# A change to a kernel

A Trainium2 kernel in raw Bass. Each change is traced through the code before it is run; then its result is given, and at the end why.

## The inputs

The reference program's inputs, by name, type and shape:

~~~text
x: float32 [1, 2048, 256]
ctx_1024: float32 [1, 1601, 256]
_lenS2: int32 [1]
L0_xattn_ln_g: float32 [256]
L0_xattn_ln_b: float32 [256]
L0_xattn_Wq: float32 [256, 1024]
L0_xattn_bq: float32 [1024]
L0_xattn_Wk: float32 [256, 1024]
L0_xattn_bk: float32 [1024]
L0_xattn_Wv: float32 [256, 1024]
L0_xattn_bv: float32 [1024]
L0_xattn_Wo: float32 [1024, 256]
L0_xattn_bo: float32 [256]
L0_ffn_gate_w: float32 [8, 256]
L0_ffn_w1: float32 [8, 512, 256]
L0_ffn_w2: float32 [8, 256, 512]
L0_ffn_w3: float32 [8, 512, 256]
~~~

## The kernel

This version passes the check below. Parts that the changes do not touch are left out, as marked.

~~~python
from contextlib import ExitStack
import concourse.bass as bass
from concourse import mybir
P = 128
F32 = mybir.dt.float32
BF16 = mybir.dt.bfloat16
I32 = mybir.dt.int32
U32 = mybir.dt.uint32
ALU = mybir.AluOpType
ACT = mybir.ActivationFunctionType
AX_X = mybir.AxisListType.X
S, D, H, HD = 2048, 256, 16, 64
L = 1601
E, FF = 8, 512
EPS = 1e-5
MASKED = -1000.0
DT = D // P
KT = -(-L // P)
LP = KT * P
ST = S // P
PAIRS = H // 2
QC = 512
CH = S // QC
QT = QC // P
VW = 2 * HD + 1
BLOCKS = 2 * CH
LAG = 2
PRING = 4
QK_UNITS = 8
FT = FF // P
WC = 2 * DT * FF + FT * D
MT = (2 * S + E * (P - 1)) // P
# ... lines 33 to 38 stand in the diff
class Plan:
    def __init__(self, kt):
        self.kt = kt
        self.gsize = [2] * (kt // 2) + [1] * (kt % 2)
# ... lines 43 to 83 left out
    def unit_block(self, u):
        kind, c = divmod(u, 4)
        n = (QC, self.kc)[kind]
        return kind, slice(c * n, (c + 1) * n), n
def for_key_count(engine, length, program):
    count = engine.value_load(length)
    def choose(plans):
        if len(plans) == 1:
            program(Plan(plans[0]))
            return
        with engine.If(count <= plans[0] * P):
            program(Plan(plans[0]))
        with engine.Else():
            choose(plans[1:])
    choose(KEY_TILES)
def need(eng, sem, index, per, count, least=0):
# ... lines 100 to 107 left out
def expert_space(we):
    words, views, at = we[:].rearrange("p e c -> p (e c)"), {}, 0
    for name, d, n, dt in (("XH", DT, S, BF16), ("XL", DT, S, BF16), ("CHI", DT, LP, BF16), ("CLO", DT, LP, BF16),
# ... lines 111 to 113 left out
                           ("w32", 3 * DT, P, F32), ("w_hi", 3 * DT, P, BF16), ("w_lo", 3 * DT, P, BF16),
                           ("wo32", H * HD // P, D, F32)):
# ... lines 116 to 123 left out
def half(w, n):
    return w[:, n // 2, (n % 2) * HALF:(n % 2 + 1) * HALF]
def build(nc, x, ctx_in, length, g, b, w_pairs, b_pairs, bv_cols, wo, bo, gate, w_exp, rope, keypos, consts, out):
    o_dram = nc.dram_tensor("attention_out", [S, H * HD], F32, kind="Internal").ap()
    x_slots = nc.dram_tensor("expert_inputs", [SLOT_ROWS, RW], F32, kind="Internal").ap()
    with ExitStack() as whole:
        def sem(name):
            return whole.enter_context(nc.semaphore(name))
        def maker(stack):
            def sb(name, shape, dt=F32):
                return stack.enter_context(nc.sbuf_tensor(name, shape, dt))
# ... lines 135 to 137 left out
        sb, _ = maker(whole)
        cst = sb("cst", [P, 2 * P + KT + E + E * E + ST + MT])
# ... lines 140 to 143 left out
        wo_hi = sb("wo_hi", [P, H * HD // P, D], BF16)
        wo_lo = sb("wo_lo", [P, H * HD // P, D], BF16)
        bias_rows = sb("bias_rows", [P, D], BF16)
        ones_b = sb("ones_b", [P, P], BF16)
        before_b = sb("before_b", [P, P], BF16)
        region = sb("region", [P, E])
        we = sb("we", [P, E, WC])
        we_pairs = we[:].rearrange("p e c -> p (e c)").bitcast(BF16).rearrange("p (e c h) -> p e c h", e=E, h=2)
        we_lo, we_hi = we_pairs[:, :, :, 0], we_pairs[:, :, :, 1]
        we_loaded = [sem(f"we_loaded{e}") for e in range(E)]
        early = expert_space(we)
        ident = cst[:, 0:P]
        rank8 = cst[:, P + KT:P + KT + 8]
        with ExitStack() as upto_attend:
# ... lines 158 to 161 left out
            w32, w_hi, w_lo = (early[k].rearrange("p (k d) n -> p k d n", d=DT) for k in ("w32", "w_hi", "w_lo"))
# ... lines 163 to 168 left out
def prepare(nc, sem, maker, have):
# ... lines 170 to 174 left out
    bias_rows, ones_b, before_b, region, rank8 = (have[k] for k in ("bias_rows", "ones_b", "before_b", "region", "rank8"))
# ... lines 176 to 180 left out
    NT = KT + ST
    with ExitStack() as ctx:
        sb, pb = maker(ctx)
        Z = sb("Z", [P, NT, D])
# ... lines 185 to 188 left out
        gb = sb("gb", [P, 2, DT])
        b_valid = sb("b_valid", [P, DT, LP])
# ... lines 191 to 201 left out
        key0 = sb("key0", [P, DT])
        from_key0 = sb("from_key0", [P, DT])
# ... lines 204 to 206 left out
        bo_b = sb("bo_b", [P, D])
# ... lines 208 to 235 left out
        turns = [(CHI, CLO, d, t, min(4, KT - t), 0) for t in range(0, KT, 4) for d in range(DT)]
        turns += [(XH, XL, d, t, min(4, ST - t), KT) for t in range(0, ST, 4) for d in range(DT)]
        C_TURNS = sum(at == 0 for *_, at in turns)
        with nc.Block() as block:
# ... lines 240 to 253 left out
            def _(act):
# ... lines 255 to 286 left out
                for d in range(DT):
# ... lines 288 to 298 left out
            def _(dve):
# ... lines 300 to 304 left out
                def moments_of(r):
                    mine = [(n, t, z) for n, (rr, t, z) in enumerate(groups) if rr == r]
                    for n, t, z in mine:
# ... lines 308 to 311 left out
                    for n, t, z in mine:
# ... lines 313 to 320 left out
                def normalise(r):
                    for n, (rr, t, z) in enumerate(groups):
                        if rr == r:
                            for j in range(t, z):
                                ins = dve.tensor_scalar(Z[:, j, :], Z[:, j, :], mv[:, n, j - t, 0:1], rstd[:, n, j - t:j - t + 1],
                                                        ALU.subtract, ALU.mult)
                            ins.then_inc(x_normed, 1)
                def scale(n):
# ... lines 329 to 332 left out
                    dve.scalar_tensor_tensor(out=T32[:, n % NS, 0:k * P], in0=tp[n % NB][:, 0:k, :].rearrange("p k c -> p (k c)"),
                                             scalar=gb[:, 0, d:d + 1], in1=b_valid[:, d, t * P:(t + k) * P],
                                             op0=ALU.mult, op1=ALU.add).then_inc(scaled, 1)
                def low(n):
                    hi, lo, d, t, k, at = turns[n]
                    dve.wait_ge(hi_made, n + 1)
                    dve.tensor_tensor(lo[:, d, t * P:(t + k) * P], T32[:, n % NS, 0:k * P],
                                      hi[:, d, t * P:(t + k) * P], ALU.subtract).then_inc(lo_made, 1)
# ... lines 341 to 352 left out
                gs = slice(0, C_GROUPS)
# ... lines 354 to 360 left out
                dve.wait_ge(turned, DT)
                for d in range(DT):
                    dve.tensor_scalar(key0[:, d:d + 1], tp[d][:, 0, 0:1], gb[:, 0, d:d + 1], gb[:, 1, d:d + 1],
                                      ALU.mult, ALU.add).then_inc(key0_made, 1)
                dve.wait_ge(key0_made, DT)
                dve.tensor_tensor(from_key0[:], gb[:, 1, :], key0[:], ALU.subtract).then_inc(from_key0_made, 1)
                reciprocals(1)
                normalise(1)
                dve.wait_ge(b_valid_made, DT)
# ... lines 370 to 380 left out
                dve.tensor_tensor(ropek[:, 0, :], ropek[:, 0, :], invalid[:], ALU.add)
# ... lines 382 to 385 left out
                dve.tensor_tensor(bo_b[:], bias_bank[:, 0:D], bo_b[:], ALU.add).then_inc(bias_made, 1)
# ... lines 387 to 389 left out
                dve.scalar_tensor_tensor(out=bias_rows[P // 2:P, :], in0=bo_b[P // 2:P, :], scalar=2.0 / P, in1=bias_rows[P // 2:P, :],
                                         op0=ALU.mult, op1=ALU.subtract)
            @block.gpsimd
            def _(pool):
                pool.memset(zeros[:, 0:D], 0.0)
                pool.memset(zeros[:].bitcast(I32)[:, D:D + 1], S)
                pool.memset(zeros[:, D + 1:D + 2], 0.0)
# ... lines 397 to 400 left out
                pool.tensor_tensor(w_lo[:], w32[:], w_hi[:], ALU.subtract).then_inc(w_lo_made, 1)
# ... lines 402 to 425 left out
def attend(nc, sem, maker, have):
# ... lines 427 to 433 left out
    x_slots, zeros, zeroed = (have[k] for k in ("x_slots", "zeros", "zeroed"))
    w_exp, we, we_loaded, early = (have[k] for k in ("w_exp", "we", "we_loaded", "early"))
    with ExitStack() as ctx:
        sb, pb = maker(ctx)
# ... lines 438 to 495 left out
        with nc.Block() as block:
            @block.tensor
            def _(pe):
                def program(pl):
# ... lines 500 to 573 left out
                    def slot(p, s, last):
# ... lines 575 to 586 left out
                    def pair(p, last):
                        for s in range(LAG, BLOCKS * pl.groups + LAG):
                            slot(p, s, last)
# ... lines 590 to 601 left out
                    for s in range(LAG):
                        slot(0, s, False)
# ... lines 604 to 606 left out
            def _(act):
                def program(pl):
                    def load_weights(pair, least=0):
                        need(act, w_lo_made, pair, 1, 0, least)
                        act.dma_start(w32[:], w_pairs[bass.ds(pair, 1)].rearrange("a p k c n -> p (a k) c n")).then_inc(w_loaded, 16)
                        need(act, cos_done, pair, QK_UNITS, 0, least)
                        act.dma_start(bqk[:], b_pairs[bass.ds(pair, 1)].rearrange("a p k -> p (a k)")).then_inc(w_loaded, 16)
# ... lines 614 to 661 left out
                    def slot(p, s, last):
# ... lines 663 to 669 left out
                    def pair(p, last):
                        for s in range(LAG, BLOCKS * pl.groups + LAG):
                            slot(p, s, last)
# ... lines 673 to 690 left out
                    for s in range(LAG):
                        slot(0, s, False)
# ... lines 693 to 695 left out
            def _(dve):
                def program(pl):
                    def cosines(pair, u, least=0):
# ... lines 699 to 702 left out
                        dve.scalar_tensor_tensor(out=by_cos[:, u % 2, 0:n], in0=pj[:, 0:n], scalar=bqk[:, kind:kind + 1],
                                                 in1=(ropeq, ropek)[kind][:, 0, cols], op0=ALU.add, op1=ALU.mult).then_inc(cos_done, 1)
                    def turn_q(pair, u, least=0):
# ... lines 706 to 709 left out
                        dve.tensor_tensor(turned[:, u % 2, 0:n], by_cos[:, u % 2, 0:n], by_sin[:, 0:n], ALU.add).then_inc(q_turned, 1)
                    def v_lo(pair, v, least=0):
                        ts = pl.v_tiles(v)
                        need(dve, v_hi_made, pair, pl.v_units, v + 1, least)
                        for a in range(2):
                            ins = dve.tensor_tensor(next_v[:, a, ts[0]:ts[-1] + 1, 0:HD],
                                                    pj[:, 0:len(ts) * P].rearrange("p (t c) -> p t c", c=P)[:, :, a * HD:(a + 1) * HD],
                                                    next_v[:, a, ts[0]:ts[-1] + 1, HD:2 * HD], ALU.subtract)
# ... lines 718 to 726 left out
                    def low(p, s):
                        g = pl.gsize[s % pl.groups]
                        need(dve, exp_done, p, BLOCKS * pl.kt, pl.tiles_of(s)[-1][0] + 1 + 2)
                        dve.tensor_tensor(prob_lo[:, s % PRING, 0:g, :], prob[:, s % PRING, 0:g, :],
                                          hi_half(prob[:, s % PRING, 0:g, :])[:, :, 1::2], ALU.subtract).then_inc(lo_dve, 1)
# ... lines 732 to 734 left out
                    def slot(p, s, last):
# ... lines 736 to 745 left out
                    def pair(p, last):
                        for s in range(LAG, BLOCKS * pl.groups + LAG):
                            slot(p, s, last)
# ... lines 749 to 774 left out
                    for s in range(LAG):
                        slot(0, s, False)
# ... lines 777 to 779 left out
            def _(pool):
                def program(pl):
                    def split_weights(pair, least=0):
                        need(pool, w_hi_made, pair, 1, 1, least)
                        pool.tensor_tensor(w_lo[:], w32[:], w_hi[:], ALU.subtract).then_inc(w_lo_made, 1)
# ... lines 785 to 789 left out
                    def turn_k(pair, u, least=0):
# ... lines 791 to 795 left out
                        pool.tensor_tensor(turned[:, u % 2, 0:n], by_cos[:, u % 2, 0:n], by_sin[:, 0:n], ALU.add).then_inc(k_turned, 1)
                    def qk_lo(pair, u, least=0):
                        kind, cols, n = pl.unit_block(u)
                        need(pool, qk_hi_made, pair, QK_UNITS, u + 1, least)
                        pool.tensor_tensor(next_lo[kind][:, cols], turned[:, u % 2, 0:n], next_hi[kind][:, cols],
                                          ALU.subtract).then_inc(qk_lo_made, 1)
                    def low(p, s):
                        g = pl.gsize[s % pl.groups]
                        need(pool, exp_done, p, BLOCKS * pl.kt, pl.tiles_of(s)[-1][0] + 1 + 2)
                        pool.tensor_tensor(prob_lo[:, s % PRING, 0:g, :], prob[:, s % PRING, 0:g, :],
                                           hi_half(prob[:, s % PRING, 0:g, :])[:, :, 1::2], ALU.subtract).then_inc(lo_pool, 1)
# ... lines 807 to 813 left out
                    def output(p, i):
                        need(pool, rden_made, p, BLOCKS, i + 1)
                        need(pool, o_stored[i % 2], p, 16 * BLOCKS // 2, 16 * (i // 2 + 1))
                        pool.tensor_tensor(o_out[:, i % 2, :, :], o_raw[:, i % 2, :, 0:HD], rden[:, i % 2, :].unsqueeze(2).to_broadcast([P, QT, HD]),
                                           ALU.mult).then_inc(o_made, 1)
                    def slot(p, s, last):
# ... lines 820 to 824 left out
                    def pair(p, last):
                        for s in range(LAG, BLOCKS * pl.groups + LAG):
                            slot(p, s, last)
# ... lines 828 to 843 left out
                    pool.tensor_tensor(wo_lo[:], wo32[:], wo_hi[:], ALU.subtract)
                    for s in range(LAG):
                        slot(0, s, False)
# ... lines 847 to 849 left out
            def _(sp):
                def program(pl):
                    def load_expert(e):
# ... lines 853 to 860 left out
                        sp.dma_start(we[:, e, :], w_exp[e]).then_inc(we_loaded[e], 16)
# ... lines 862 to 868 left out
                    def load_q(pair, a):
                        need(sp, qk_lo_made, pair, QK_UNITS, 4, 0 if isinstance(pair, int) else 1)
                        r = slice(a * HD, (a + 1) * HD)
# ... lines 872 to 874 left out
                    def load_k(pair, a):
                        need(sp, qk_lo_made, pair, QK_UNITS, 8, 0 if isinstance(pair, int) else 1)
                        n = pl.kt * P
                        r = slice(a * HD, (a + 1) * HD)
# ... lines 879 to 884 left out
                    def clear(p, k):
                        n = p * PAIR_CLEARS + k
                        if k < PAIR_CLEARS and n < CLEARS:
                            sp.dma_start(x_slots[n * P:(n + 1) * P, :], zeros[:]).then_inc(zeroed, 16)
                    def store(p, i):
# ... lines 890 to 892 left out
                        sp.dma_start(rows[:, :, bass.ds(p * P + a * HD, HD)], o_out[:, i % 2, :, :]).then_inc(o_stored[i % 2], 16)
# ... lines 894 to 932 left out
def experts(nc, sem, maker, have):
    x, gate, o_dram, out, wo_hi, wo_lo = (have[k] for k in ("x", "gate", "o_dram", "out", "wo_hi", "wo_lo"))
    bias_rows, ones_b, before_b, region = (have[k] for k in ("bias_rows", "ones_b", "before_b", "region"))
    ident, ident_b, eps_col, rank8, cst, x_slots, zeroed = (have[k] for k in (
        "ident", "ident_b", "eps_col", "rank8", "cst", "x_slots", "zeroed"))
    we, we_hi, we_lo, we_loaded = (have[k] for k in ("we", "we_hi", "we_lo", "we_loaded"))
    with ExitStack() as both:
        sb, _ = maker(both)
# ... lines 941 to 960 stand in the diff
        owner_f = sb("owner_f", [1, 2, MT])
        owner = sb("owner", [1, MT], I32)
        scatter_f = sb("scatter_f", [1, 2, MT])
        scatters = sb("scatters", [1, MT], I32)
        row_f = sb("row_f", [1, 3, MT])
# ... lines 966 to 972 stand in the diff
    x, gate, o_dram, ident, eps_col, x1, yrows, logits, cst, out, x1_stored = (have[k] for k in (
        "x", "gate", "o_dram", "ident", "eps_col", "x1", "yrows", "logits", "cst", "out", "x1_stored"))
    rank8, x_slots, zeroed = (have[k] for k in ("rank8", "x_slots", "zeroed"))
    g8, pick, top, ew, chosen, before_b, ones_b, region, count, filled, tiles, tri = (have[k] for k in (
        "g8", "pick", "top", "ew", "chosen", "before_b", "ones_b", "region", "count", "filled", "tiles", "tri"))
    slot_of, slot_f, slot, first_low, ew_part, high_weight, ended, skipped, owner_f, owner = (have[k] for k in (
        "slot_of", "slot_f", "slot", "first_low", "ew_part", "high_weight", "ended", "skipped", "owner_f", "owner"))
    scatter_f, scatters, row_f, tile_row = (have[k] for k in ("scatter_f", "scatters", "row_f", "tile_row"))
    high_weighted, high_weights_set, scattered_low, scattered_high, owner_made = (have[k] for k in (
        "high_weighted", "high_weights_set", "scattered_low", "scattered_high", "owner_made"))
    at = P + KT + E
    experts_before = cst[:, at + P:at + P + E * E]
    multiples = cst[:, at + P + E * E:at + P + E * E + ST]
    tile_numbers = cst[:, at + P + E * E + ST:at + P + E * E + ST + MT]
    first_row, partition = multiples, cst[:, P:P + 1]
    row_weights = yrows[:, :, D + 1]
    we, we_hi, we_lo, we_loaded = (have[k] for k in ("we", "we_hi", "we_lo", "we_loaded"))
    wo_hi, wo_lo, bias_rows = (have[k] for k in ("wo_hi", "wo_lo", "bias_rows"))
    J = H * HD // P
    out, yrows, we, we_hi, we_lo, we_loaded = (have[k] for k in ("out", "yrows", "we", "we_hi", "we_lo", "we_loaded"))
    ident_b, x_slots, x1_stored = (have[k] for k in ("ident_b", "x_slots", "x1_stored"))
    slot, high_weight, owner, scatters, tile_row = (have[k] for k in ("slot", "high_weight", "owner", "scatters", "tile_row"))
    high_weighted, high_weights_set, scattered_low, scattered_high, owner_made = (have[k] for k in (
        "high_weighted", "high_weights_set", "scattered_low", "scattered_high", "owner_made"))
    W3, W2 = DT * FF, 2 * DT * FF
    TURN = 6
    with ExitStack() as ctx:
        sb, pb = maker(ctx)
# ... lines 1001 to 1004 left out
        gate_sb = sb("gate_sb", [P, DT, E])
# ... lines 1006 to 1011 left out
        YF = sb("YF", [P, 2, DT, P])
        ot = [pb(f"ot{i}", [P, 2, 4, P]) for i in range(2)]
        wp = [pb(f"wp{i}", [P, 512]) for i in range(2)]
        yt = pb("yt", [P, 4, P])
        gp = pb("gp", [P, 512])
        o_loaded = [sem(f"o_loaded{i}") for i in range(OB)]
        x_in_loaded = [sem(f"x_in_loaded{c}") for c in range(CH)]
        gate_loaded = sem("gate_loaded")
        ids_made, shift_made = sem("ids_made"), sem("shift2_made")
        ot_ready, oh_made, ol_made = sem("ot_ready"), sem("oh_made"), sem("ol_made")
        wp_ready, x1_made, st_made, mv_made, sd_made, rs_made, nm_made = (sem(n) for n in (
            "wp_ready", "x1_made", "st_made", "mv_made", "sd_made", "rs_made", "nm_made"))
# ... lines 1024 to 1033 stand in the diff
        x_lo = sb("x_lo", [P, 2, D], BF16)
        hid_hi = sb("hid_hi", [P, 2, FF], BF16)
        xT = sb("xT", [P, 2, 2, DT, P], BF16)
        act_s = sb("act_s", [P, 2, FF])
        hid = sb("hid", [P, 2, FF])
        hid_lo = sb("hid_lo", [P, 2, FF], BF16)
        hT = sb("hT", [P, 2, 2, FT, P], BF16)
        y_out = sb("y_out", [P, TURN, D])
        banks = [ot[i][:, k].rearrange("p n c -> p (n c)") for i in range(2) for k in range(2)]
        p1, p3 = banks[0], banks[1]
        pxt = banks[2].bitcast(BF16)[:, 0:2 * D].rearrange("p (h d c) -> p h d c", h=2, d=DT)
        pht = [bank.bitcast(BF16).rearrange("p (h f c) -> p h f c", h=2, f=FT) for bank in (banks[3], wp[1][:])]
        py = [yt[:].rearrange("p n c -> p (n c)"), gp[:]]
        rows_placed = sem("rows_placed")
        load_turn = sem("load_turn")
        x_tile = [sem(f"x_tile{i}") for i in range(TURN)]
        hid_hi_made = sem("hid_hi_made")
        x_hi_made, x_lo_made, xt_ready, xt_made = sem("x_hi_made"), sem("x_lo_made"), sem("xt_ready"), sem("xt_made")
        up1_ready, up3_ready = sem("up1_ready"), sem("up3_ready")
        silu_made = sem("silu_made")
        hid_made = sem("hid_made")
# ... lines 1055 to 1060 left out
        row_weights = yrows[:, :, D + 1]
        def body(program, engine):
            program(0, range(1, MT), True)
        with nc.Block() as block:
            @block.sync
            def _(sp):
                for t in range(ST):
# ... lines 1068 to 1070 left out
                for c in range(CH):
                    sp.wait_ge(x1_made, QT * (c + 1))
                    sp.dma_start(out[0, c * QC:(c + 1) * QC, :].rearrange("(t p) d -> p t d", p=P),
                                 x1[:, c * QT:(c + 1) * QT, :]).then_inc(x1_stored, 16)
                def load(i, q=0):
# ... lines 1076 to 1079 left out
                    row = sp.value_load(tile_row[0:1, bass.ds(q * TURN + i, 1)], min_val=0, max_val=E * S)
                    sp.wait_ge(rows_placed, sp.value_load(scatters[0:1, bass.ds(q * TURN + i, 1)], min_val=1, max_val=2))
                    sp.dma_start(x_in[:, i % TURN, :], x_slots[bass.ds(row, P), :]).then_inc(x_tile[i % TURN], 16)
                def turn(q, tiles_, last):
                    for j in tiles_:
                        if not last or j + TURN < tiles_.stop:
# ... lines 1086 to 1093 stand in the diff
            @block.scalar
            def _(act):
                def load_x(c):
                    act.dma_start(x1[:, c * QT:(c + 1) * QT, :],
                                  x[0, c * QC:(c + 1) * QC, :].rearrange("(t p) d -> p t d", p=P)).then_inc(x_in_loaded[c], 16)
                load_x(0)
                act.dma_start(gate_sb[:], gate).then_inc(gate_loaded, 16)
                def exponential(c):
                    act.wait_ge(routed, c + 1)
                    act.activation(ew[:, 0, :], top[:, 2, :], ACT.Exp).then_inc(exp_made, 1)
                for step in range(STEPS):
                    t = step
                    if t < ST:
# ... lines 1107 to 1110 left out
                    t = step - 2
                    if 0 <= t < ST:
# ... lines 1113 to 1115 left out
                    t = step - 3
                    if 0 <= t < ST:
                        act.wait_ge(rs_made, t + 1)
                        act.wait_ge(shift_made, min(2 * t + 2, ST + t))
                        act.activation(shift[:, t % 2:t % 2 + 1], neg_mean[:, t % 2:t % 2 + 1], ACT.Identity,
                                       scale=rstd[:, t % 2:t % 2 + 1]).then_inc(shift_made, 1)
                        act.wait_ge(shift_made, min(2 * t + 3, ST + t + 1))
                        act.activation(yrows[:, t, 0:D], x1[:, t, :], ACT.Identity, scale=rstd[:, t % 2:t % 2 + 1],
                                       bias=shift[:, t % 2:t % 2 + 1]).then_inc(nm_made, 1)
                    t = step - 4
                    if 0 <= t < ST:
                        act.wait_ge(yt_ready, t + 1)
                        if t >= 2:
                            act.wait_ge(gp_ready, t - 1)
# ... lines 1130 to 1138 stand in the diff
                    act.activation(act_s[:, i % 2, :], p1[:], ACT.Silu).then_inc(silu_made, 1)
                def high_x(i):
                    act.wait_ge(x_tile[i % TURN], 16 * (i // TURN + 1))
                    if i >= 2:
                        act.wait_ge(xt_ready, i - 1)
                    act.activation(x_hi[:, i % 2, :], x_in[:, i % TURN, 0:D], ACT.Copy).then_inc(x_hi_made, 1)
# ... lines 1145 to 1151 left out
                def results(i, q=0):
                    need(act, down_ready, q, TURN, i + 1 + 2)
                    need(act, y_stored[i % TURN], q, 16, 16 * (i // TURN))
                    act.activation(y_out[:, i % TURN, :], py[i % 2][:, 0:D], ACT.Identity,
                                   scale=x_in[:, i % TURN, D + 1:D + 2]).then_inc(y_made, 1)
# ... lines 1157 to 1174 left out
            @block.gpsimd
            def _(pool):
                def scatter_low(c):
                    if c == 0:
# ... lines 1179 to 1196 stand in the diff
                    if n % 2 == 0:
                        pool.wait_ge(we_loaded[n // 2], 16)
                    pool.tensor_tensor(half(we_lo, n), half(we, n), half(we_hi, n), ALU.subtract)
# ... lines 1200 to 1208 stand in the diff
                    if i >= 1:
                        pool.wait_ge(y_stored[(i - 1) % TURN], 16 * ((i - 1) // TURN + 1))
# ... lines 1211 to 1223 stand in the diff
                pool.sem_inc(rows_placed, 1)
                pool.wait_ge(x1_stored, 16 * CH)
                for i in range(MT):
                    store(i)
                pool.wait_ge(y_stored[(MT - 1) % TURN], 16 * ((MT - 1) // TURN + 1))
            @block.vector
            def _(dve):
                chain = [0]
                def then(ins):
                    chain[0] += 1
# ... lines 1234 to 1245 stand in the diff
                        then(dve.tensor_reduce(top[:, 3, :], g8[1][:], AX_X, ALU.max))
                        then(dve.tensor_tensor(pick[k][:], g8[1][:], wide(3), ALU.is_equal))
                        if k == 0:
                            then(dve.scalar_tensor_tensor(out=g8[2][:], in0=pick[0][:], scalar=-3e38, in1=left,
                                                          op0=ALU.mult, op1=ALU.add))
                            left = g8[2][:]
                    dve.tensor_tensor(chosen[:, batch(c), :], pick[0][:], pick[1][:], ALU.add).then_inc(chosen_made, 1)
# ... lines 1253 to 1260 stand in the diff
                        then(dve.tensor_reduce(slot_f[:, k, :], g8[k][:], AX_X, ALU.add))
                    then(dve.tensor_tensor(slot_f[:, 2, :], slot_f[:, 0, :], slot_f[:, 1, :], ALU.min))
                    then(dve.tensor_tensor(slot_f[:, 3, :], slot_f[:, 0, :], slot_f[:, 1, :], ALU.max))
                    dve.tensor_copy(slot[:, :, batch(c)], slot_f[:, 2:4, :]).then_inc(slots_made, 1)
                def weights(c):
                    dve.wait_ge(exp_made, c + 1)
                    then(dve.tensor_scalar(ew[:, 1, :], ew[:, 0, :], 1.0, None, ALU.add))
                    then(dve.reciprocal(ew[:, 2, :], ew[:, 1, :]))
                    then(dve.tensor_tensor(ew[:, 3, :], ew[:, 0, :], ew[:, 2, :], ALU.mult))
                    then(dve.tensor_tensor(first_low[:, 0, :], slot_f[:, 0, :], slot_f[:, 1, :], ALU.is_lt))
                    then(dve.tensor_tensor(first_low[:, 1, :], slot_f[:, 0, :], slot_f[:, 1, :], ALU.is_gt))
                    for k, (into, done) in enumerate(((row_weights[:, batch(c)], low_weighted), (high_weight[:, batch(c)], high_weighted))):
                        for m in range(2):
                            then(dve.tensor_tensor(ew_part[:, 2 * k + m, :], ew[:, 2 + m, :], first_low[:, (k + m) % 2, :], ALU.mult))
                        dve.tensor_tensor(into, ew_part[:, 2 * k, :], ew_part[:, 2 * k + 1, :], ALU.add).then_inc(done, 1)
                    dve.wait_ge(high_weighted, c + 1)
                def owners():
                    dve.wait_ge(counted, 1)
                    then(dve.tensor_copy(count[:], counts))
                    then(dve.tensor_tensor(filled[:], count[:].unsqueeze(2).to_broadcast([P, E, ST]),
                                           multiples.unsqueeze(1).to_broadcast([P, E, ST]), ALU.is_gt))
                    then(dve.tensor_reduce(tiles[:, 0, :], filled[:], AX_X, ALU.add))
                    then(dve.tensor_tensor(tri[:], tiles[:, 0, :].unsqueeze(1).to_broadcast([P, E, E]),
                                           experts_before.rearrange("p (a b) -> p a b", b=E), ALU.mult))
                    then(dve.tensor_reduce(tiles[:, 1, :], tri[:], AX_X, ALU.add))
                    then(dve.tensor_tensor(tiles[:, 2, :], tiles[:, 1, :], tiles[:, 0, :], ALU.add))
                    then(dve.tensor_scalar(tiles[:, 3, :], tiles[:, 0, :], -float(P), float(S), ALU.mult, ALU.add))
                    then(dve.tensor_tensor(ended[:], tile_numbers[0:1, :].unsqueeze(2).to_broadcast([1, MT, E]),
                                           tiles[0:1, 2, :].unsqueeze(1).to_broadcast([1, MT, E]), ALU.is_ge))
                    then(dve.tensor_reduce(owner_f[:, 0, :], ended[:], AX_X, ALU.add))
                    then(dve.tensor_scalar(owner_f[:, 1, :], owner_f[:, 0, :], float(E - 1), None, ALU.min))
                    then(dve.tensor_copy(owner[:], owner_f[:, 1, :]))
                    then(dve.tensor_tensor(skipped[:], ended[:, :, 0:E - 1],
                                           tiles[0:1, 3, 0:E - 1].unsqueeze(1).to_broadcast([1, MT, E - 1]), ALU.mult))
                    then(dve.tensor_reduce(row_f[:, 0, :], skipped[:], AX_X, ALU.add))
                    then(dve.scalar_tensor_tensor(out=row_f[:, 1, :], in0=tile_numbers[0:1, :], scalar=float(P), in1=row_f[:, 0, :],
                                                  op0=ALU.mult, op1=ALU.add))
# ... lines 1298 to 1300 left out
                    then(dve.tensor_scalar(scatter_f[:, 1, :], scatter_f[:, 0, :], 1.0, None, ALU.add))
                    dve.tensor_copy(scatters[:], scatter_f[:, 1, :]).then_inc(owner_made, 1)
                for step in range(STEPS):
                    t = step - 3
                    if 0 <= t < ST:
                        dve.wait_ge(sd_made, t + 1)
                        dve.reciprocal(rstd[:, t % 2:t % 2 + 1], std[:, t % 2:t % 2 + 1]).then_inc(rs_made, 1)
                    t = step - 2
                    if 0 <= t < ST:
# ... lines 1310 to 1312 left out
                        dve.tensor_tensor(x1[:, t, :], wp[t % 2][:, 0:D], x1[:, t, :], ALU.add).then_inc(x1_made, 1)
                        dve.wait_ge(x1_made, t + 1)
                        dve.bn_stats(stats[:, t % 2, :], x1[:, t, :]).then_inc(st_made, 1)
                        dve.wait_ge(st_made, t + 1)
                        dve.bn_aggr(mv[:, t % 2, :], stats[:, t % 2, :]).then_inc(mv_made, 1)
                    t = step
                    if t < ST:
# ... lines 1320 to 1337 stand in the diff
                    dve.tensor_tensor(x_lo[:, i % 2, :], x_in[:, i % TURN, 0:D], x_hi[:, i % 2, :], ALU.subtract).then_inc(x_lo_made, 1)
                def turn_x(i, q=0):
                    need(dve, xt_ready, q, TURN, i + 1)
                    dve.tensor_copy(xT[:, i % 2, :, :, :], pxt[:]).then_inc(xt_made, 1)
# ... lines 1342 to 1345 left out
                def low(i, q=0):
                    need(dve, hid_hi_made, q, TURN, i + 1)
                    dve.tensor_tensor(hid_lo[:, i % 2, :], hid[:, i % 2, :], hid_hi[:, i % 2, :], ALU.subtract).then_inc(hid_lo_made, 1)
# ... lines 1349 to 1369 left out
                split_x(2)
                body(turn, dve)
                turn_low(MT - 1)
            @block.tensor
# ... lines 1374 to 1387 stand in the diff
                    if t < ST:
                        pe.wait_ge(o_loaded[t % OB], 16 * (t // OB + 1))
                        if t >= 2:
                            pe.wait_ge(ol_made, t - 1)
                        for j in range(J):
                            ins = pe.transpose(ot[t % 2][:, j // 4, j % 4, :], o_in[:, t % OB, j * P:(j + 1) * P], ident)
                        ins.then_inc(ot_ready, 1)
                    t = step - 1
                    if 0 <= t < ST:
# ... lines 1397 to 1409 stand in the diff
                        if t >= 1:
                            pe.wait_ge(yf_made, t)
                        for d in range(DT):
                            ins = pe.transpose(yt[:, d, :], yrows[:, t, d * P:(d + 1) * P], ident)
                        ins.then_inc(yt_ready, 1)
                    t = step - 5
                    if 0 <= t < ST:
# ... lines 1417 to 1431 stand in the diff
                def turn_x(i, q=0):
                    need(pe, x_lo_made, q, TURN, i + 1)
                    need(pe, xt_made, q, TURN, i)
                    for d in range(DT):
                        pe.transpose(pxt[:, 0, d, :], x_hi[:, i % 2, d * P:(d + 1) * P], ident_b[:])
                    for d in range(DT):
                        ins = pe.transpose(pxt[:, 1, d, :], x_lo[:, i % 2, d * P:(d + 1) * P], ident_b[:])
                    ins.then_inc(xt_ready, 1)
                def up(expert, which, i, q=0):
# ... lines 1441 to 1445 left out
                    steps = [(h, w, d) for d in range(DT) for h, w in ((0, we_hi), (0, we_lo), (1, we_hi))]
                    for n, (h, w, d) in enumerate(steps):
                        at = which * W3 + d * FF
                        ins = pe.matmul((p1, p3)[which][:], xT[:, i % 2, h, d, :],
                                        w[:, bass.ds(expert, 1), at:at + FF].rearrange("p a c -> p (a c)"),
# ... lines 1451 to 1461 left out
                def down(expert, i, q=0):
# ... lines 1463 to 1465 left out
                    for f in range(FT):
                        for n, (h, w) in enumerate(((0, we_hi), (0, we_lo), (1, we_hi))):
                            at = W2 + f * D
                            ins = pe.matmul(py[i % 2][:, 0:D], hT[:, i % 2, h, f, :],
                                            w[:, bass.ds(expert, 1), at:at + D].rearrange("p a c -> p (a c)"),
                                            start=f == 0 and n == 0, stop=f == FT - 1 and n == 2)
                    ins.then_inc(down_ready, 1)
                def turn(q, tiles_, last):
                    def owner_of(j):
                        return pe.value_load(owner[0:1, bass.ds(q * TURN + j, 1)], min_val=0, max_val=E - 1)
                    before, mine = owner_of(0), owner_of(1)
                    for j in tiles_:
                        up(mine, 0, j, q)
                        turn_hidden(j - 1, q)
                        up(mine, 1, j, q)
                        if not last or j + 1 < tiles_.stop:
                            turn_x(j + 1, q)
                        down(before, j - 1, q)
                        if j + 1 < tiles_.stop:
                            before, mine = mine, owner_of(j + 1)
                pe.sem_inc(down_ready, 2)
                pe.wait_ge(owner_made, 1)
                first = pe.value_load(owner[0:1, 0:1], min_val=0, max_val=E - 1)
                turn_x(0)
                up(first, 0, 0)
                up(first, 1, 0)
                turn_x(1)
                body(turn, pe)
                turn_hidden(MT - 1)
                down(pe.value_load(owner[0:1, MT - 1:MT], min_val=0, max_val=E - 1), MT - 1)
_INS = ["x", "ctx_1024", "_lenS2", "L0_xattn_ln_g", "L0_xattn_ln_b", "w_pairs", "b_pairs", "bv_cols", "L0_xattn_Wo",
        "L0_xattn_bo", "gate", "w_exp", "rope", "keypos", "consts"]
def kernel(**inputs):
# ... lines 1499 to 1504 left out
    def by_pair(w):
        return w.reshape(DT, P, PAIRS, P).transpose(2, 1, 0, 3)
# ... lines 1507 to 1510 left out
    a["gate"] = a["L0_ffn_gate_w"].T.reshape(DT, P, E).transpose(1, 0, 2)
# ... lines 1512 to 1522 left out
    a["consts"] = np.concatenate([np.eye(P, dtype=np.float32), key.reshape(KT, P).T,
# ... lines 1524 to 1526 left out
                                  np.tile(P * np.arange(ST, dtype=np.float32), (P, 1)),
# ... lines 1528 to 1534 left out
    out = nc.dram_tensor("out", [1, S, D], F32, kind="ExternalOutput").ap()
# ... lines 1536 to 1538 left out
~~~

## The check

Each version is built for the chip and then run in the instruction-level simulator with its race detector on. The run must end, and the outputs must be finite and agree with the reference within bounds. A version can fail by a data race, a semaphore race, a deadlock, NaN or inf, wrong values, a read of memory that it has not written, or a refusal by the build. The simulator fills memory that was never written with NaN and refuses most reads of bytes that still belong to an earlier tile.

## Change 1, to the kernel above

~~~diff
--- before.py
+++ after.py
@@ -33,6 +33,8 @@
 KEY_TILES = (10, 11, 12, 13)
 RW = D + 2
 HALF = WC // 2
+RT = 8
+ROUTES = ST // RT
 SLOT_ROWS = E * S + P
 CLEARS = SLOT_ROWS // P
 PAIR_CLEARS = -(-CLEARS // (PAIRS - 1))
@@ -941,20 +943,20 @@
         x1 = sb("x1", [P, ST, D])
         yrows = sb("yrows", [P, ST, RW])
         logits = sb("logits", [P, ST, E])
-        g8 = [sb(f"g8_{i}", [P, QT, E]) for i in range(3)]
-        pick = [sb(f"pick{i}", [P, QT, E]) for i in range(2)]
-        top = sb("top", [P, 4, QT])
-        ew = sb("ew", [P, 4, QT])
+        g8 = [sb(f"g8_{i}", [P, RT, E]) for i in range(3)]
+        pick = [sb(f"pick{i}", [P, RT, E]) for i in range(2)]
+        top = sb("top", [P, 4, RT])
+        ew = sb("ew", [P, 4, RT])
         chosen = sb("chosen", [P, ST, E], BF16)
         count = sb("count", [P, E])
         filled = sb("filled", [P, E, ST])
         tiles = sb("tiles", [P, 4, E])
         tri = sb("tri", [P, E, E])
-        slot_of = sb("slot_of", [P, QT, E])
-        slot_f = sb("slot_f", [P, 4, QT])
+        slot_of = sb("slot_of", [P, RT, E])
+        slot_f = sb("slot_f", [P, 4, RT])
         slot = sb("slot", [P, 2, ST], U32)
-        first_low = sb("first_low", [P, 2, QT])
-        ew_part = sb("ew_part", [P, 4, QT])
+        first_low = sb("first_low", [P, 2, RT])
+        ew_part = sb("ew_part", [P, 4, RT])
         high_weight = sb("high_weight", [P, ST])
         ended = sb("ended", [1, MT, E])
         skipped = sb("skipped", [1, MT, E - 1])
@@ -966,7 +968,7 @@
         tile_row = sb("tile_row", [1, MT], I32)
         x1_stored = sem("x1_stored")
         high_weighted, high_weights_set = sem("high_weighted"), sem("high_weights_set")
-        scattered_low, scattered_high = [sem(f"scattered_low{c}") for c in range(CH)], sem("scattered_high")
+        scattered_low, scattered_high = [sem(f"scattered_low{c}") for c in range(ROUTES)], sem("scattered_high")
         owner_made = sem("owner_made")
         project_and_mix(nc, sem, maker, locals())
 def project_and_mix(nc, sem, maker, have):
@@ -1024,10 +1026,10 @@
         yt_ready, yf_made, gp_ready, gp_read = (sem(n) for n in ("yt_ready", "yf_made", "gp_ready", "gp_read"))
         routed, picked, exp_made, chosen_made, pc_ready, pc_read, counted, slots_made, low_weighted = (sem(n) for n in (
             "routed", "picked", "exp_made", "chosen_made", "pc_ready", "pc_read", "counted", "slots_made", "low_weighted"))
-        pc = gp[:, E:E + ST * E]
-        counts = wp[0][:, 0:E]
+        pc = wp[0][:, D:D + ST * E]
+        counts = wp[1][:, 0:E]
         def batch(c):
-            return slice(c * QT, (c + 1) * QT)
+            return slice(c * RT, (c + 1) * RT)
         STEPS = ST + 5
         x_in = sb("x_in", [P, TURN, RW])
         x_hi = sb("x_hi", [P, 2, D], BF16)
@@ -1086,8 +1088,8 @@
                             load(j + TURN, q)
                 sp.sem_inc(rows_placed, 1)
                 sp.wait_ge(owner_made, 1)
-                for c in range(CH):
-                    sp.wait_ge(scattered_low[c], 16 * QT)
+                for c in range(ROUTES):
+                    sp.wait_ge(scattered_low[c], 16 * RT)
                 for i in range(TURN + 1):
                     load(i)
                 body(turn, sp)
@@ -1130,9 +1132,9 @@
                         act.activation(YF[:, t % 2, :, :], yt[:, 0:DT, :], ACT.Copy).then_inc(yf_made, 1)
                     if step % QT == 0 and step // QT + 1 < CH:
                         load_x(step // QT + 1)
-                    if step >= 2 * QT + 1 and (step - 1) % QT == 0:
-                        exponential((step - 1) // QT - 2)
-                exponential(CH - 1)
+                    if step == RT + 6:
+                        exponential(0)
+                exponential(1)
                 def silu(i, q=0):
                     need(act, up1_ready, q, TURN, i + 1)
                     need(act, hid_made, q, TURN, i)
@@ -1179,18 +1181,10 @@
                         pool.wait_ge(zeroed, 16 * CLEARS)
                     pool.wait_ge(slots_made, c + 1)
                     pool.wait_ge(low_weighted, c + 1)
-                    pool.wait_ge(nm_made, QT * (c + 1))
-                    for t in range(c * QT, (c + 1) * QT):
+                    pool.wait_ge(nm_made, RT * (c + 1))
+                    for t in range(c * RT, (c + 1) * RT):
                         pool.indirect_dma_start(x_slots, bass.IndirectOffsetOnAxis(slot[:, 0, t:t + 1], 0),
                                                 yrows[:, t, :], None).then_inc(scattered_low[c], 16)
-                def scatter_high(c):
-                    pool.wait_ge(scattered_low[c], 16 * QT)
-                    pool.wait_ge(high_weighted, c + 1)
-                    pool.tensor_copy(row_weights[:, batch(c)], high_weight[:, batch(c)]).then_inc(high_weights_set, 1)
-                    pool.wait_ge(high_weights_set, c + 1)
-                    for t in range(c * QT, (c + 1) * QT):
-                        pool.indirect_dma_start(x_slots, bass.IndirectOffsetOnAxis(slot[:, 1, t:t + 1], 0),
-                                                yrows[:, t, :], None).then_inc(scattered_high, 16)
                 ids = yrows[:].bitcast(I32)
                 pool.tensor_scalar(ids[:, :, D], first_row, partition, None, ALU.add).then_inc(ids_made, 1)
                 for n in range(2 * E):
@@ -1200,9 +1194,6 @@
                 pool.wait_ge(ids_made, 1)
                 scatter_low(0)
                 scatter_low(1)
-                scatter_high(0)
-                scatter_low(2)
-                scatter_low(3)
                 def store(i):
                     pool.wait_ge(x_tile[i % TURN], 16 * (i // TURN + 1))
                     pool.wait_ge(y_made, i + 1 + 2)
@@ -1211,13 +1202,13 @@
                     ids = x_in[:, i % TURN, :].bitcast(I32)[:, D:D + 1]
                     pool.indirect_dma_start(out[0], bass.IndirectOffsetOnAxis(ids, 0), y_out[:, i % TURN, :], None,
                                             bounds_check=S - 1, oob_is_err=False, compute_op=ALU.add).then_inc(y_stored[i % TURN], 16)
-                for c in range(1, CH):
-                    pool.wait_ge(scattered_low[c], 16 * QT)
+                for c in range(ROUTES):
+                    pool.wait_ge(scattered_low[c], 16 * RT)
                     pool.wait_ge(high_weighted, c + 1)
-                    some = slice(c * QT, (c + 1) * QT)
+                    some = slice(c * RT, (c + 1) * RT)
                     pool.tensor_copy(row_weights[:, some], high_weight[:, some]).then_inc(high_weights_set, 1)
                     pool.wait_ge(high_weights_set, c + 1)
-                    for t in range(c * QT, (c + 1) * QT):
+                    for t in range(c * RT, (c + 1) * RT):
                         pool.indirect_dma_start(x_slots, bass.IndirectOffsetOnAxis(slot[:, 1, t:t + 1], 0),
                                                 yrows[:, t, :], None).then_inc(scattered_high, 16)
                 pool.wait_ge(scattered_high, 16 * ST)
@@ -1234,12 +1225,14 @@
                     ins.then_inc(picked, 1)
                     dve.wait_ge(picked, chain[0])
                 def choose(c):
-                    ranks = rank8.unsqueeze(1).to_broadcast([P, QT, E])
+                    ranks = rank8.unsqueeze(1).to_broadcast([P, RT, E])
                     left = logits[:, batch(c), :]
-                    dve.wait_ge(gp_read, QT * (c + 1))
+                    dve.wait_ge(gp_ready, RT * (c + 1))
+                    dve.tensor_copy(left, gp[:, c * RT * E:(c + 1) * RT * E].rearrange("p (t e) -> p t e", e=E)).then_inc(gp_read, 1)
+                    dve.wait_ge(gp_read, c + 1)
                     for k in range(2):
                         def wide(row):
-                            return top[:, row, :].unsqueeze(2).to_broadcast([P, QT, E])
+                            return top[:, row, :].unsqueeze(2).to_broadcast([P, RT, E])
                         then(dve.tensor_reduce(top[:, k, :], left, AX_X, ALU.max))
                         then(dve.tensor_tensor(g8[0][:], left, wide(k), ALU.is_ge))
                         then(dve.tensor_tensor(g8[1][:], g8[0][:], ranks, ALU.mult))
@@ -1253,8 +1246,8 @@
                     dve.tensor_tensor(top[:, 2, :], top[:, 1, :], top[:, 0, :], ALU.subtract).then_inc(routed, 1)
                 def place(c):
                     dve.wait_ge(pc_ready, c + 1)
-                    dve.tensor_tensor(slot_of[:], pc[:, c * QT * E:(c + 1) * QT * E].rearrange("p (t e) -> p t e", e=E),
-                                      region[:].unsqueeze(1).to_broadcast([P, QT, E]), ALU.add).then_inc(pc_read, 1)
+                    dve.tensor_tensor(slot_of[:], pc[:, c * RT * E:(c + 1) * RT * E].rearrange("p (t e) -> p t e", e=E),
+                                      region[:].unsqueeze(1).to_broadcast([P, RT, E]), ALU.add).then_inc(pc_read, 1)
                     dve.wait_ge(pc_read, c + 1)
                     for k in range(2):
                         then(dve.tensor_tensor(g8[k][:], slot_of[:], pick[k][:], ALU.mult))
@@ -1320,18 +1313,15 @@
                         dve.wait_ge(oh_made, t + 1)
                         dve.tensor_tensor(OL[:, t % 2, :, :], ot[t % 2][:].rearrange("p b k c -> p (b k) c"), OH[:, t % 2, :, :],
                                           ALU.subtract).then_inc(ol_made, 1)
-                    if step >= 2 * QT + 1 and (step - 1) % QT == 0:
-                        place((step - 1) // QT - 2)
-                    if step >= 2 * QT + 2 and (step - 2) % QT == 0:
-                        weights((step - 2) // QT - 2)
-                    t = step - 5
-                    if 0 <= t < ST:
-                        dve.wait_ge(gp_ready, t + 1)
-                        dve.tensor_copy(logits[:, t, :], gp[:, 0:E]).then_inc(gp_read, 1)
-                    if step >= 2 * QT and step % QT == 0:
-                        choose(step // QT - 2)
-                place(CH - 1)
-                weights(CH - 1)
+                    if step == RT + 5:
+                        choose(0)
+                    if step == RT + 6:
+                        place(0)
+                    if step == RT + 7:
+                        weights(0)
+                choose(1)
+                place(1)
+                weights(1)
                 owners()
                 def split_x(i):
                     dve.wait_ge(x_hi_made, i + 1)
@@ -1374,14 +1364,16 @@
             def _(pe):
                 def places(c):
                     pe.wait_ge(chosen_made, c + 1)
-                    mine = pc[:, c * QT * E:(c + 1) * QT * E]
+                    if c > 0:
+                        pe.wait_ge(pc_read, c)
+                    mine = pc[:, c * RT * E:(c + 1) * RT * E]
                     pe.matmul(mine, before_b[:], chosen[:, batch(c), :].rearrange("p t e -> p (t e)"), start=True, stop=False)
-                    for t in range(c * QT):
-                        pe.matmul(mine, ones_b[:], chosen[:, t:t + 1, :].to_broadcast([P, QT, E]), start=False, stop=False)
-                    for t in range(c * QT, (c + 1) * QT - 1):
-                        ins = pe.matmul(mine[:, (t + 1 - c * QT) * E:QT * E], ones_b[:],
-                                        chosen[:, t:t + 1, :].to_broadcast([P, (c + 1) * QT - 1 - t, E]),
-                                        start=False, stop=t == (c + 1) * QT - 2)
+                    for t in range(c * RT):
+                        pe.matmul(mine, ones_b[:], chosen[:, t:t + 1, :].to_broadcast([P, RT, E]), start=False, stop=False)
+                    for t in range(c * RT, (c + 1) * RT - 1):
+                        ins = pe.matmul(mine[:, (t + 1 - c * RT) * E:RT * E], ones_b[:],
+                                        chosen[:, t:t + 1, :].to_broadcast([P, (c + 1) * RT - 1 - t, E]),
+                                        start=False, stop=t == (c + 1) * RT - 2)
                     ins.then_inc(pc_ready, 1)
                 for step in range(STEPS):
                     t = step
@@ -1397,13 +1389,16 @@
                         pe.wait_ge(ol_made, t + 1)
                         if t >= 2:
                             pe.wait_ge(x1_made, t - 1)
+                        if t == RT + 6:
+                            pe.wait_ge(pc_read, 1)
                         steps = [(z, w, j) for j in range(J) for z, w in ((OH, wo_hi), (OH, wo_lo), (OL, wo_hi))]
                         pe.matmul(wp[t % 2][:, 0:D], ones_b[:], bias_rows[:], start=True, stop=False)
                         for n, (z, w, j) in enumerate(steps):
                             ins = pe.matmul(wp[t % 2][:, 0:D], z[:, t % 2, j, :], w[:, j, :], start=False, stop=n == len(steps) - 1)
                         ins.then_inc(wp_ready, 1)
-                    if step >= 2 * QT + 1 and (step - 1) % QT == 0:
-                        places((step - 1) // QT - 2)
+                    if step == RT + 6:
+                        pe.wait_ge(x1_made, RT + 5)
+                        places(0)
                     t = step - 4
                     if 0 <= t < ST:
                         pe.wait_ge(nm_made, t + 1)
@@ -1417,15 +1412,13 @@
                         pe.wait_ge(yf_made, t + 1)
                         if t == 0:
                             pe.wait_ge(gate_loaded, 16)
-                        else:
-                            pe.wait_ge(gp_read, t)
-                        if t >= QT and t % QT == 0:
-                            pe.wait_ge(pc_read, t // QT)
+                        if t == RT:
+                            pe.wait_ge(gp_read, 1)
                         for d in range(DT):
-                            ins = pe.matmul(gp[:, 0:E], YF[:, t % 2, d, :], gate_sb[:, d, :], start=d == 0, stop=d == DT - 1)
+                            ins = pe.matmul(gp[:, t * E:(t + 1) * E], YF[:, t % 2, d, :], gate_sb[:, d, :], start=d == 0, stop=d == DT - 1)
                         ins.then_inc(gp_ready, 1)
-                places(CH - 1)
-                pe.wait_ge(x1_made, ST - 1)
+                places(1)
+                pe.wait_ge(x1_made, ST)
                 for t in range(ST):
                     ins = pe.matmul(counts, ones_b[:], chosen[:, t, :], start=t == 0, stop=t == ST - 1)
                 ins.then_inc(counted, 1)
~~~

### Trace

1. Hunks in order.
 - Constants RT = 8 and ROUTES = 16 // 8 = 2.
 - SBUF tiles `g8`, `pick`, `top`, `ew`, `slot_of`, `slot_f`, `first_low`, `ew_part` widen from QT = 4 to RT = 8.
 - `scattered_low` shrinks to two semaphores.
 - `pc` moves from bank `gp` to `wp[0]` columns 256 to 383; `counts` moves from `wp[0]` to `wp[1]` columns 0 to 7.
 - sync waits `16 * RT` on two semaphores.
 - ACT calls `exponential(0)` at step 14 and `exponential(1)` after the loop.
 - gpsimd drops `scatter_high`, does two `scatter_low`, then a high loop over c = 0, 1.
 - DVE: `choose` copies 64 logits from `gp` itself; the calls move to steps 13, 14, 15 and after the loop.
 - PE: `places` gains a `pc_read` wait; projection 14 waits on `pc_read`; gate results go to `gp[:, t * E:(t + 1) * E]`.

2. Widened tiles. Growth per partition is 5 × 128 B for `g8` and `pick`, 128 for `slot_of`, 4 × 64 for `top`, `ew`, `slot_f`, `ew_part`, and 64 for `first_low`: about 1.1 KB. The total cannot be formed from the printed lines. Shapes agree: `slot[:, :, batch(c)]` is [P, 2, 8], as is `slot_f[:, 2:4, :]`.

3. Gate results in one bank. For t = 0..15 the columns are 0:8 up to 120:128, within 512. Question: does `start=d == 0` for t = 7 spoil columns of t = 0..6? The Trainium skill's PSUM page states that a first matmul clears bits over the 2 KiB bank and leaves the data. Each t finishes both d before the next starts, so no open group loses a partial sum. The columns stay readable.

4. `gp` bank conflict. `choose(0)` waits `gp_ready` 8, then reads columns 0:64. PE's next gate matmul is t = 8 at step 13, which waits `gp_read` 1, incremented by that copy. `choose(1)` waits `gp_ready` 16, after which PE writes `gp` only as `py[1]`, behind `owner_made`. ACT waits only on `gp_ready`, for YF reuse. The removed per-t `gp_read` wait protected columns that were overwritten each t; these are now distinct. `gp_read` reaches 1 and 2, matching `dve.wait_ge(gp_read, c + 1)`. That copy is waited for before `left` is reduced, which the skill's VectorE page demands of same-engine read-after-write.

5. `pc` in `wp[0]`, first batch. At PE step 14 the projection is t = 13, into `wp[1]`. `places(0)` then waits `x1_made` 13, so t = 12, the last even projection, has been read by DVE. It writes columns 256:320. The next write of `wp[0]` is projection 14 at step 15, behind `pc_read` 1, which is incremented by `place(0)`'s read. No PE write meets a DVE read there. The read also precedes the clearing by projection 14.

6. `pc`, second batch. `places(1)` runs after the loop and waits `chosen_made` 2 and `pc_read` 1. Could DVE still be reading `wp[0]` for x1 of t = 14? `choose(1)` is issued after the DVE loop, and the loop executes `dve.wait_ge(x1_made, t + 1)` for every t; `chosen_made` 2 therefore follows that read. The matmuls: start over `mine` (64 columns), t = 0..7 broadcast to [P, 8, 8], then t = 8..14 into `mine[:, (t - 7) * 8:64]`, the last being columns 56:64 with one tile and stop. The prefix counts are right, and `chosen` holds both batches by then.

7. `counts` in `wp[1]`. PE waits `x1_made` 16, so projection 15 has been read. `place(1)` may read `wp[0]` at the same time, another bank. `wp[1]` is reused as `pht[1]`; PE first waits `owner_made`, incremented at the end of `owners`, after `counts` was copied and waited for through `then`. `wp[0]` appears in no expert bank list, so `pc` has no later writer.

8. Deadlock at steps 13 to 15.
 - DVE 13: x1 of t = 11 needs `wp_ready` 12 (PE step 12); OL of t = 13 needs PE's transposes at the head of step 13; `choose(0)` needs `gp_ready` 8 from PE step 12. PE 13 reaches its gate wait with only DVE 13 needed.
 - PE 14: projection 13 needs `ol_made` 14 (DVE 13); `places(0)` needs `x1_made` 13 (DVE 14, t = 12, fed by PE 13) and `chosen_made` 1 (DVE 13).
 - DVE 14: OL of t = 14 needs PE's transposes, which head step 14, and ACT's OH; its producer lines are left out. Then `place(0)` needs `pc_ready` 1.
 - ACT 14: t = 10 needs `yt_ready` 11, issued by PE after `places(0)`; nothing in `places(0)` needs ACT's later part. `exponential(0)` needs `routed` 1, from DVE 13.
 - DVE 15: `weights(0)` needs `exp_made` 1. PE 15 needs `pc_read` 1 from DVE 14.
 No cycle.

9. Shared scratch between batches. `exponential(1)` overwrites `ew[:, 0]`; it waits `routed` 2, issued after `weights(0)`, which ends with `dve.wait_ge(high_weighted, 1)`. `choose(1)` overwrites `top` after `exp_made` 1 was waited for. `pick` is used by `place(0)` before `choose(1)` rewrites it; `slot_f` is read by `weights(0)` before `place(1)`.

10. Scatters. `scatter_low(0)` waits `slots_made` 1, `low_weighted` 1 and `nm_made` 8, then posts eight DMAs, giving 128 on `scattered_low[0]`. `scatter_low(1)` waits 2, 2 and 16. Question: can the high loop overwrite `row_weights` while a low DMA reads `yrows`? For c = 0 it waits 128 on `scattered_low[0]`, all eight DMAs at full count, and `high_weighted` 1; for c = 1 the analogous values. `high_weights_set` reaches 1 then 2, with waits c + 1. DVE's writes for batch 1 touch other columns of `yrows` and `slot` than the DMAs of batch 0.

11. Removed `scatter_high(0)`. Its waits were on `scattered_low[0]`, `high_weighted` and `high_weights_set`; the loop now starting at c = 0 carries all three. Total `scattered_high` is 16 × 16 = 256, as `pool.wait_ge(scattered_high, 16 * ST)` asks. Sync waits both low semaphores at 128 before `load`, and `rows_placed` still receives two increments. Lines 1298 to 1300 are left out and unchanged.

12. Operands. The `choose` copy reads one PSUM input and writes fp32 SBUF; `place` has one PSUM input and one SBUF broadcast. Gpsimd touches no PSUM. All are legal.

13. Weighing. No fault was followed to the end. The riskiest new access is `pc` sharing `wp[0]` with the projections; `pe.wait_ge(x1_made, RT + 5)` and `pe.wait_ge(pc_read, 1)` at t = 14 close both sides. What stays uncertain is the unseen lines and the SBUF total. The forecast is a pass.

Verdict before the run: it passes the check (chance of passing: 88 in 100).

### Result

The version failed with a data race.

~~~text
RaceCondition: Single-core race (core 0)
READ(we) without proper synchronization with prior op WRITE(we) which is Pool instruction #377, but this READ is only synchronized with Pool instructions through #376.
Prior Instruction I-88935 :  PL TensorTensor wait:S[we_loaded0]>=16 out=[dt.bfloat16@we_set:[[49152, 128], [2, 1536]]] in=[dt.float32@we_set:[[24576, 128], [1, 1536]], dt.bfloat16@we_set+1:[[49152, 128], [2, 1536]]] op=AluOpType.subtract 
Current Instruction I-90890 :  PE Matmult out=[dt.float32@ot0_set:[[1024, 128], [1, 512]]] in=[dt.bfloat16@we_set:R[PE_tmp_90888][[49152, 128], [2, 512]], dt.bfloat16@xT_set:[[1024, 128], [1, 128]]] start_tensor_calc=False stop_tensor_calc=False tile_size=(128, 128) tile_position=(0, 0) 
~~~

## Trying a fix

The message sets Pool #377, the `half(we_lo, n)` subtraction waiting on `we_loaded0` (n = 0), against a PE read of `we`; the write's even bf16 offset and the step 2 of both name `we_lo`. #376, printed just before, is the `ids` write, all that `pool.wait_ge(ids_made, 1)` covers. Before the change, `scatter_high(0)` waited for `high_weights_set` after all 16 subtractions, and `scatter_low(2)` and `(3)` carried that through `scattered_low` to SP's loads and `x_tile`. Removing `scatter_high(0)` left both low scatters ahead of any such wait; a tile whose `scatters` is 1 skips the final `rows_placed`. One repair is to complete all 16 writes before the scatters. Moving the `ids` write behind them makes the existing wait cover them, without restoring `scatter_high` or adding a count.

~~~diff
--- before.py
+++ after.py
@@ -1187,9 +1187,9 @@
                                                 yrows[:, t, :], None).then_inc(scattered_low[c], 16)
                 ids = yrows[:].bitcast(I32)
-                pool.tensor_scalar(ids[:, :, D], first_row, partition, None, ALU.add).then_inc(ids_made, 1)
                 for n in range(2 * E):
                     if n % 2 == 0:
                         pool.wait_ge(we_loaded[n // 2], 16)
                     pool.tensor_tensor(half(we_lo, n), half(we, n), half(we_hi, n), ALU.subtract)
+                pool.tensor_scalar(ids[:, :, D], first_row, partition, None, ALU.add).then_inc(ids_made, 1)
                 pool.wait_ge(ids_made, 1)
                 scatter_low(0)
~~~

The `ids` write now follows all 16 subtractions, so its awaited completion precedes every low scatter, and the SP waits, `x_tile` and the transposes pass that order to PE. Counts and space are unchanged. Column D stays apart from ACT's columns 0:D and DVE's column D + 1. The remaining risks are a left-out early waiter on `ids_made` and a second fault hidden behind this late race; both look small. Chance of passing: 88 in 100.

The patched version passed the check.

The run confirms that the race is gone and that no second fault that this check reports hid behind it; the patched version was not run on a chip. The patch cures the fault: the awaited `ids` write now follows all 16 splits. It gives up doing that write ahead of the splits, and holds `scatter_low(0)` and `scatter_low(1)` until the splits are complete. An increment on the splits with a wait in PE before `up(first, 0, 0)` would leave those scatters free.

## Why change 1 failed

The rule, from the message and the Trainium skill's GPSIMD page: issue order on Pool is not completion. A reader needs a wait, its own or one passed on through other engines, on the semaphore of the producer or of a later Pool compute instruction, or a Pool drain passed on in the same way. Before the change that later instruction was the `row_weights` copy in `scatter_high(0)`, awaited before the third low scatter was issued.

Chip, not run: unclear. Each Q7 core is first in, first out, but cores may lag one another. The DMA chain lies between the splits and PE's reads, yet no wait in it covers the splits on all eight cores, so a late split is not ruled out.

The trace in hindsight. Step 11 fell short: "the loop now starting at c = 0 carries all three". The waits survive, but after both low scatters. No step asked what else the removed wait ordered, and none visited the reads of `we_lo` in `up`. The printed code showed it: the splits have no `then_inc`, `ids_made` comes from the instruction before them, and `load` can pass `rows_placed` at 1.

Step 11's count of two `rows_placed` increments was right but does not order the first tiles. In step 2, `first_low` grows by 2 × 4 × 4 = 32 bytes, not 64; the sum is 1056 bytes, so the conclusion stands. Step 13's pass falls with step 11.

To carry over. When a change moves or removes a semaphore wait on the Pool engine, list the earlier Pool accesses whose completion that wait proved and that no other wait covers. Then trace whether the instructions that depend on them still have a path from the completion of the access itself or of a later Pool compute instruction or drain.
